# A change to a kernel

A Trainium2 kernel in raw Bass. Each change is traced through the code before it is run; then its result is given, and at the end why.

## The inputs

The reference program's inputs, by name, type and shape:

~~~text
x: float32 [8, 128, 256]
ctx_2048: float32 [8, 128, 256]
mask_BxSxS2_ff0: float32 [8, 128, 128]
mask_BxS2_bk0: bool [8, 128]
g_xattn: float32 [4]
g_ffn: float32 [4]
L0_xattn_ssm_kernel: float32 [16, 256]
L0_xattn_D: float32 [16]
L0_ffn_router_w: float32 [32, 256]
L0_ffn_e_bias: float32 [32]
L0_ffn_W_gate: float32 [32, 256, 128]
L0_ffn_W_up: float32 [32, 256, 128]
L0_ffn_W_down: float32 [32, 128, 256]
L0_ffn_shared_gate: float32 [256, 256]
L0_ffn_shared_up: float32 [256, 256]
L0_ffn_shared_down: float32 [256, 256]
L1_xattn_Wq: float32 [256, 256]
L1_xattn_bq: float32 [256]
L1_xattn_Wkv: float32 [256, 512]
L1_xattn_bkv: float32 [512]
L1_xattn_Wp: float32 [256, 256]
L1_xattn_bp: float32 [256]
L1_ffn_router_w: float32 [16, 256]
L1_ffn_router_bias: float32 [16]
L1_ffn_Wu: float32 [16, 256, 128]
L1_ffn_Wg: float32 [16, 256, 128]
L1_ffn_Wd: float32 [16, 128, 256]
L1_ffn_Su: float32 [1, 256, 256]
L1_ffn_Sg: float32 [1, 256, 256]
L1_ffn_Sd: float32 [1, 256, 256]
L2_xattn_Wq: float32 [256, 256]
L2_xattn_bq: float32 [256]
L2_xattn_Wk: float32 [256, 256]
L2_xattn_bk: float32 [256]
L2_xattn_Wv: float32 [256, 256]
L2_xattn_bv: float32 [256]
L2_ffn_gate_w: float32 [1024, 256]
L2_ffn_gate_b: float32 [1024]
L2_ffn_val_w: float32 [1024, 256]
L2_ffn_val_b: float32 [1024]
L2_ffn_out_w: float32 [256, 1024]
L2_ffn_out_b: float32 [256]
L3_ffn_Wg: float32 [256, 8]
L3_ffn_w1: float32 [8, 256, 1024]
L3_ffn_w2: float32 [8, 1024, 256]
~~~

## The kernel

This version passes the check below. Parts that the changes do not touch are left out, as marked.

~~~python
from contextlib import ExitStack
import concourse.bass as bass
from concourse import mybir
P = 128
NT = 8
T = P * NT
D = 256
DC = D // P
LN_EPS = 1e-5
MAGIC = 12582912.0
F32 = mybir.dt.float32
BF16 = mybir.dt.bfloat16
# ... lines 13 to 20 left out
class Chain:
    def __init__(self, eng, sem):
        self.eng, self.sem, self.n = eng, sem, 0
    def mark(self, ins):
        self.n += 1
        return ins.then_inc(self.sem, 1)
    def wait(self):
        self.eng.wait_ge(self.sem, self.n)
    def step(self, ins):
        self.mark(ins)
        self.wait()
def build(nc, A, out):
    ctx = ExitStack()
    sems = {}
    def sem(name):
        if name not in sems:
            sems[name] = ctx.enter_context(nc.semaphore(name))
        return sems[name]
    def sb(name, shape, dt=F32):
        return ctx.enter_context(nc.sbuf_tensor(name, shape, dt))
    with ctx:
        psum = ctx.enter_context(nc.psum_tensor("psum", [P, 8 * 512], F32))
        bank = [psum[:, i * 512:(i + 1) * 512] for i in range(8)]
        x = sb("x", [P, NT, D])
        xn = sb("xn", [P, NT, D])
        xnT = sb("xnT", [P, DC, T])
        ctok = sb("ctok", [P, NT, D])
        cT = sb("cT", [P, DC, T])
# ... lines 49 to 56 left out
        mv = sb("mv", [P, NT, 2])
        std = sb("std", [P, NT])
        rstd = sb("rstd", [P, NT])
        newt = sb("newt", [P, NT])
        var_eps = sb("var_eps", [P, NT])
        both = sb("both", [P, ARENA + WRING])
        arena = both[:, 0:ARENA]
        wring = both[:, ARENA:ARENA + WRING]
        class Region:
            def __init__(self, buf, size):
                self.buf, self.at, self.size = buf, 0, size
# ... lines 68 to 98 left out
        def merge_stats(seq):
            if unmerged:
                seq.wait()
            for t in unmerged:
                seq.mark(nc.vector.bn_aggr(mv[:, t, :], stats[:, t, :]))
            unmerged.clear()
        def tile_stats(seq, tiles):
            merge_stats(seq)
# ... lines 107 to 138 stand in the diff
        def transpose_T(pe, src, blocks, before_tile=None):
            for half in range(2):
                for t in range(4):
                    if before_tile:
                        before_tile(half * 4 + t)
                    for c in range(DC):
                        last = nc.tensor.transpose(bank[2 * half + c][:, t * P:(t + 1) * P],
                                                   src[:, half * 4 + t, c * P:(c + 1) * P], ident[:])
# ... lines 147 to 153 stand in the diff
        cTr = r.f32(DC, T)
        flip = r.f32(P)
# ... lines 156 to 162 left out
        def l0x_sync(sp):
            sp.dma_start(ctok[:], A["ctx"].rearrange("b s d -> s b d")).then_inc(sem("ctx_loaded"), 16)
# ... lines 165 to 170 left out
        def l0x_scalar(act):
# ... lines 172 to 175 left out
            evacuate_T(act, cT, sem("cT_blocks"), sem("cT_ready"), 0)
# ... lines 177 to 208 left out
        def l0x_tensor(pe):
            pe.wait_ge(sem("ident_ready"), 3)
            pe.wait_ge(sem("ctx_loaded"), 16)
            transpose_T(pe, ctok, sem("cT_blocks"))
# ... lines 213 to 218 left out
            pe.wait_ge(sem("xnT_ready"), 4)
# ... lines 220 to 236 left out
        def l0x_vector(dve, seq):
            ln_vector(dve, seq, 0)
            dve.wait_ge(sem("xnT_ready"), 4)
            for h in range(H0):
# ... lines 241 to 244 left out
                for c in range(DC):
                    q = xnT[:, c, :].rearrange("p (b s) -> p b s", b=NT)[:, :, h * HD0:(h + 1) * HD0]
# ... lines 247 to 254 left out
            dve.wait_ge(sem("tg_ready"), 1)
            for t in range(0, NT, 2):
# ... lines 257 to 262 stand in the diff
                                                        x[:, t:t + 2, :].rearrange("p a d -> p (a d)"),
                                                        ALU.mult, ALU.add))
            seq.wait()
            tile_stats(seq, (NT - 2, NT - 1))
        def added_up(before, **counts):
            return {what: before.get(what, 0) + n for what, n in counts.items()}
        class Moe:
            BIG = 8192.0
            def __init__(self, name, E, K, C, gate, rows_buf, r, stores, earlier=None):
                self.name, self.E, self.K, self.C, self.gate = name, E, K, C, gate
                self.slots = E * C
                self.y_done = 16 * stores
                self.before = earlier.totals() if earlier else {}
                self.blocks = self.slots // P
                self.part = 4 * ((self.blocks + 11) // 12)
                assert self.slots % P == 0
                self.x_dram = nc.dram_tensor(f"{name}_x_dram", [self.slots + K * T, D], F32)
                self.y_dram = nc.dram_tensor(f"{name}_y_dram", [self.slots, D], F32)
                self.rows = rows_buf
                self.rowsT = r.f32(DC, self.slots)
                self.weight = r.f32(NT, E)
                self.sel = r.f32(NT, E)
                self.selb = r.bf16(NT, E)
                self.keep = r.f32(NT, E)
                self.code = r.f32(NT, E)
                self.wkeep = r.f32(NT, E)
                self.code8 = r.f32(NT, 8)
                self.kcode = r.f32(NT, K)
                self.kept = r.f32(NT, K)
                self.slot = r.f32(NT, K)
                self.idx_f = r.f32(NT, K)
                self.match = r.f32(NT, K, E)
                self.kweight = r.f32(NT, K)
                self.gathered = r.f32(8, D)
                self.code_base = sb(f"{name}_code_base", [P, E])
                self.spare = sb(f"{name}_spare", [P, NT, K])
                self.idx_to = sb(f"{name}_idx_to", [P, NT, K], I32)
                self.idx_from = sb(f"{name}_idx_from", [P, NT, K], I32)
            def sem(self, what):
                return sem(f"moe_{what}")
            def wait(self, eng, what, n):
                eng.wait_ge(self.sem(what), n + self.before.get(what, 0))
# ... lines 305 to 309 left out
            def clear_rows(self, sp):
                sp.wait_ge(sem("small_consts"), 1)
                sp.dma_start(self.x_dram[0:self.slots, :].rearrange("(g p) d -> p g d", p=P),
                             bcast(zeros[:], 1, self.blocks)).then_inc(self.sem("cleared"), 16)
# ... lines 314 to 318 left out
            def positions_tensor(self, pe, ps):
                E = self.E
# ... lines 321 to 328 left out
            def slots_vector(self, dve, seq, ps):
                E, K = self.E, self.K
# ... lines 331 to 351 left out
            def scatter_gpsimd(self, pool):
                self.wait(pool, "idx_ready", 2)
                self.wait(pool, "cleared", 16)
                for t in range(NT):
                    for k in range(self.K):
                        nc.gpsimd.indirect_dma_start(
                            out=self.x_dram[:, :], out_offset=bass.IndirectOffsetOnAxis(ap=self.idx_to[:, t, k:k + 1], axis=0),
                            in_=xn[:, t, :], in_offset=None).then_inc(self.sem("scattered"), 16)
            def load_rows_sync(self, sp):
                self.wait(sp, "scattered", 16 * NT * self.K)
                rows = self.x_dram[0:self.slots, :].rearrange("(g p) d -> p g d", p=P)
                for n in range(3):
                    some = slice(self.part * n, min(self.part * (n + 1), self.blocks))
                    sp.dma_start(self.rows[:, some, :], rows[:, some, :]).then_inc(self.sem(f"part{n}_loaded"), 16)
            def rows_tensor(self, pe):
                n = 0
                for g0 in range(0, self.blocks, 4):
                    self.wait(pe, f"part{g0 // self.part}_loaded", 16)
# ... lines 370 to 416 left out
        class Dense:
            def __init__(self, name, n, gate, w, loaded, hid, scratch, scale=None, earlier=0, ends=False):
                self.name, self.n, self.gate, self.w, self.loaded = name, n, gate, w, loaded
                self.hid, self.scratch, self.scale, self.earlier = hid, scratch, scale, earlier
                self.ends = ends
            def sem(self, what):
                return sem(f"dense_{what}")
            def wait(self, eng, what, n):
                per_chunk = 4 if what in ("down_done", "x_added") else 2
                eng.wait_ge(self.sem(what), n + per_chunk * self.earlier)
# ... lines 427 to 451 left out
            def tensor(self, pe):
                for m in range(self.n + 1):
                    if m < self.n:
                        self.up_tensor(pe, m)
                    if m:
                        self.down_tensor(pe, m - 1)
# ... lines 458 to 465 left out
            def vector(self, dve, seq):
# ... lines 467 to 474 left out
                def down(m):
                    for v in range(4 * m, 4 * m + 4):
# ... lines 477 to 488 left out
                        else:
                            for i in range(2):
                                ins = nc.vector.scalar_tensor_tensor(x[:, t + i, :], bank[4 + v % 4][:, i * D:(i + 1) * D],
# ... lines 492 to 509 left out
        before = sb("before", [P, P], BF16)
# ... lines 511 to 566 left out
        def l0f_gpsimd2(pool):
            moe0.scatter_gpsimd(pool)
# ... lines 569 to 577 stand in the diff
            last.then_inc(sem("router0_done"), 1)
            moe0.positions_tensor(pe, bank[5])
# ... lines 580 to 638 left out
        def l0f_vector(dve, seq):
# ... lines 640 to 672 left out
            moe0.wait(dve, "rowsT_ready", (moe0.blocks + 3) // 4 * DC)
# ... lines 674 to 708 left out
        wq2 = sb("wq2", [P, DC, D])
# ... lines 710 to 760 left out
        def l1x_sync(sp):
            sp.wait_ge(sem("small_consts"), 4)
            for dst, src in ((wq2[:], A["l1_wq"].rearrange("(c p) n -> p c n", p=P)),
# ... lines 764 to 769 left out
                sp.dma_start(dst, src).then_inc(sem("l1x_loaded"), 16)
# ... lines 771 to 796 left out
        def turned2(eng, n):
            if turned_by_tensor(n):
                eng.wait_ge(sem("rT2_by_scalar"), tensor_turns(n + 1))
            else:
                by_dma = sum(not turned_by_tensor(m) for m in range(n % RSLOTS2, n + 1, RSLOTS2))
                eng.wait_ge(sem(f"rT2_ready{n % RSLOTS2}"), 16 * by_dma)
# ... lines 803 to 808 left out
        def pair_copied(eng, n):
            eng.wait_ge(sem("qkT2_ready"), n + 1)
            if n >= H2 // 2:
                eng.wait_ge(sem("qT2_ready"), n + 1 - H2 // 2)
        def l1x_values_tensor(pe):
            pe.wait_ge(sem("l1x_loaded"), L1X_LOADS)
            for f in range(DC):
                for half in range(2):
                    for c in range(DC):
                        last = nc.tensor.matmul(bank[2 * f + half], wkv2[:, c, D + f * P:D + (f + 1) * P],
                                                cT[:, c, half * 512:(half + 1) * 512], start=(c == 0), stop=(c == DC - 1))
# ... lines 820 to 827 stand in the diff
                    if t % 2:
                        last.then_inc(sem("qk2_done"), 1)
            def turn_pairs(src, numbers):
                for n in numbers:
                    if n >= 4:
                        pair_copied(pe, n - 4)
                    for t in range(NT):
                        last = nc.tensor.transpose(bf(4 + n % 4)[:, t * P:(t + 1) * P],
                                                   src[:, t, 2 * (n % 8):2 * (n % 8) + 2, :].rearrange("p a b -> p (a b)"), identb[:])
                    last.then_inc(sem("qkT2_blocks"), 1)
            project(4, cT, wkv2[:, :, 0:D])
# ... lines 839 to 846 stand in the diff
                for c in range(DC):
                    last = nc.tensor.transpose(bf(t // 4)[:, (t % 4 * DC + c) * P:(t % 4 * DC + c + 1) * P],
# ... lines 849 to 872 left out
            def values(n):
# ... lines 874 to 878 left out
                dst = bank[6][:, (h % GH2 * NT + t) * HD2:(h % GH2 * NT + t + 1) * HD2]
# ... lines 880 to 897 left out
            for t in range(NT):
                ps = bank[4 + t // 2][:, t % 2 * D:(t % 2 + 1) * D]
# ... lines 900 to 953 left out
        def l1x_values_vector(dve, seq):
# ... lines 955 to 961 left out
            nc.vector.tensor_scalar(vi2, vT2, MAGIC, None, ALU.subtract).then_inc(sem("vi2_ready"), 1)
        def take2(dve, seq, j, dst, first, n, banks=4):
# ... lines 964 to 969 left out
        def steps2(seq, src, am, s, inv, scale):
            seq.step(nc.vector.tensor_reduce(am, src.rearrange("p t (h d) -> p (t h) d", h=H2), AX.X, ALU.max, apply_absolute_value=True))
            seq.step(nc.vector.tensor_scalar(s, am, scale / 127.0, 1e-8, ALU.mult, ALU.max))
            seq.step(nc.vector.reciprocal(inv, s))
            if scale != 1.0:
                seq.step(nc.vector.tensor_scalar(inv, inv, scale, None, ALU.mult))
        def times2(src, by):
            v3 = src.rearrange("p t (h d) -> p (t h) d", h=H2)
            return nc.vector.tensor_tensor(v3, v3, bcast(by, 2, HD2), ALU.mult)
        def round2(src):
            flat = src.rearrange("p t d -> p (t d)")
            return nc.vector.tensor_scalar(flat, flat, MAGIC, MAGIC, ALU.add, ALU.subtract)
        def combine0_vector(dve, seq):
            k3 = kf2.rearrange("p t (h d) -> p (t h) d", h=H2)
            ka = ka2.rearrange("p t h r -> p (t h) r")
            def part(i):
                dve.wait_ge(sem("ka2_high"), i + 1)
                dve.wait_ge(sem("kd2_ready"), i + 1)
                return nc.vector.tensor_tensor(k3 if i == 0 else ka[:, :, 2 * HD2:3 * HD2], k3,
                                               ka[:, :, i * HD2:(i + 1) * HD2], ALU.subtract)
            meanwhile = (
                (2, lambda: seq.mark(nc.vector.memset(ka[:, :, 3 * HD2:ROWS], 0.0))),
                (4, lambda: take2(dve, seq, 1, kf2, 4, 0)),
                (8, lambda: steps2(seq, kf2, amk2, sk2, isk2, 1.0)),
                (13, lambda: seq.step(times2(kf2, isk2))),
# ... lines 995 to 1001 stand in the diff
                step()
                done = n
            moe0.combine_vector(dve, done, seq=seq)
        def l1x_vector(dve, seq):
            ln_vector(dve, seq, 2)
            for half in range(2):
                four, some = slice(4 * half, 4 * half + 4), slice(4 * half * H2, (4 * half + 4) * H2)
                qf = qf2[:, four, :]
# ... lines 1010 to 1013 left out
                nc.vector.tensor_copy(qa2[:, four, :, 0:3 * HD2].rearrange("p t h (a d) -> p (t h) a d", a=3),
# ... lines 1015 to 1025 left out
            def scale_out(g):
                dve.wait_ge(sem("e2_ready"), GH2 * NT * (g + 1))
                seq.step(nc.vector.reciprocal(rz2[:, g * GH2:(g + 1) * GH2, :], zs2[:, g * GH2:(g + 1) * GH2, :]))
# ... lines 1029 to 1041 left out
            scale_out(H2 // GH2 - 1)
            for b in range(4):
# ... lines 1044 to 1049 stand in the diff
                                                        ALU.mult, ALU.add))
            seq.wait()
            tile_stats(seq, (NT - 2, NT - 1))
        def small_softmax_vector(dve, seq, n, E, ps, shifted, probs, mx, total):
            dve.wait_ge(sem("router_logits"), n)
            lg = ps[:, 0:NT * E].rearrange("p (t e) -> p t e", t=NT)
            seq.step(nc.vector.tensor_reduce(mx, lg, AX.X, ALU.max))
            nc.vector.tensor_tensor(shifted, lg, bcast(mx, 2, E), ALU.subtract).then_inc(sem("router_shifted"), 1)
            dve.wait_ge(sem("router_exp"), n)
            seq.step(nc.vector.tensor_reduce(total, probs, AX.X, ALU.add))
            seq.step(nc.vector.reciprocal(total, total))
            seq.step(nc.vector.tensor_tensor(probs, probs, bcast(total, 2, E), ALU.mult))
# ... lines 1062 to 1069 stand in the diff
            last.then_inc(sem("router_logits"), 1)
        E3, K3, WN3 = 16, 2, 768
        rw3 = sb("rw3", [P, DC, E3])
        rbias3 = sb("rbias3", [P, E3])
        W3_AT = ARENA + 13 * WN3 - E3 * WN3
        w3 = both[:, W3_AT:W3_AT + E3 * WN3]
# ... lines 1076 to 1081 left out
        probs3 = r.f32(NT, E3)
        shifted3 = r.f32(NT, E3)
        mx3 = r.f32(NT)
        total3 = r.f32(NT)
        val3 = r.f32(NT, E3 + 8)
        top3 = r.f32(NT, 8)
        rep3 = r.f32(NT, E3 + 8)
        sel3 = r.f32(NT, E3)
        selb3 = r.bf16(NT, E3)
        weight3 = r.f32(NT, E3)
        code3 = r.f32(NT, E3)
        code3_8 = r.f32(NT, 8)
        kcode3 = r.f32(NT, K3)
        match3 = r.f32(NT, K3, E3)
# ... lines 1096 to 1110 left out
        class Grouped:
            PARTS = ((0, 3), (3, 15), (15, NB3))
            def __init__(self, earlier):
                self.before = earlier.totals()
                self.x_dram = nc.dram_tensor("grouped_x_dram", [NB3 * P, D], F32)
                self.y_dram = nc.dram_tensor("grouped_y_dram", [NB3 * P, D], F32)
            def sem(self, what):
                return sem(f"moe_{what}")
            def wait(self, eng, what, n):
                eng.wait_ge(self.sem(what), n + self.before.get(what, 0))
# ... lines 1121 to 1125 left out
        def block_wait(eng, what, n):
            eng.wait_ge(sem(f"block_{what}"), E0 + n)
        def l1f_sync(sp):
            sp.wait_ge(sem("small_loaded"), 16 * 3)
            sp.dma_start(rw3[:], A["l1_router"].rearrange("(c p) e -> p c e", p=P)).then_inc(sem("small_loaded"), 16)
            sp.dma_start(rbias3[:], A["l1_rbias"].rearrange("(o n) -> o n", o=1).to_broadcast([P, E3])).then_inc(sem("small_loaded"), 16)
        def l1f_sync2(sp):
# ... lines 1133 to 1135 left out
            for n in range(H2 * NT):
                if not turned_by_tensor(n):
                    l1x_turn_sync(sp, n)
                if n % 8 == 3:
                    some = slice(n // 8 * 2, min(n // 8 * 2 + 2, NB3))
# ... lines 1141 to 1144 left out
            for m in range(2):
                sp.dma_start(sh3[:, m, :], A["l1_experts"][E3 + m]).then_inc(sem("shared3_loaded"), 16)
            moe3.wait(sp, "scattered", 16 * NT * K3)
            for n, (lo, hi) in enumerate(moe3.PARTS):
                sp.dma_start(rows3[:, lo:hi, :], rows[:, lo:hi, :]).then_inc(moe3.sem(f"part{n}_loaded"), 16)
            for b in range(NB3):
                block_wait(sp, "y_ready", b + 1)
# ... lines 1152 to 1160 stand in the diff
            nc.tensor.matmul(ps[:, 0:NT * E3], before[:], selb3.rearrange("p t e -> p (t e)"),
                             start=True, stop=False, skip_group_check=True)
            for j in range(NT):
                last = nc.tensor.matmul(ps[:, (j + 1) * E3:(NT + 1) * E3], onesb[:], bcast(selb3[:, j, :], 1, NT - j),
# ... lines 1165 to 1171 left out
            starts = [pe.value_load(w3_offset[0:1, b:b + 1], min_val=0, max_val=(E3 - 1) * WN3) for b in range(NB3)]
            pe.wait_ge(sem("w3_loaded"), 16 * E3)
            def turn_rows(b):
                for n, (lo, hi) in enumerate(moe3.PARTS):
                    if b == lo:
                        moe3.wait(pe, f"part{n}_loaded", 16)
# ... lines 1178 to 1235 left out
        def l1f_vector(dve, seq):
# ... lines 1237 to 1247 left out
            seq.step(nc.vector.reciprocal(total3, total3))
            seq.step(nc.vector.scalar_tensor_tensor(weight3, weight3, tg[:, 5:6], bcast(total3, 2, E3), ALU.mult, ALU.mult))
            moe3.wait(dve, "pos_ready", 1)
            pos = bank[5][:, 0:NT * E3].rearrange("p (t e) -> p t e", t=NT)
            count = bank[5][:, NT * E3:(NT + 1) * E3]
            first, second = scan3[:, 0, :], scan3[:, 1, :]
            seq.step(nc.vector.tensor_scalar(first[:, 8:], count, 63.5, 1.0 / P, ALU.add, ALU.mult))
            seq.step(nc.vector.tensor_scalar(first[:, 8:], first[:, 8:], MAGIC, MAGIC, ALU.add, ALU.subtract))
            for shift in (1, 2, 4, 8):
                seq.step(nc.vector.tensor_tensor(second[:, 8:], first[:, 8:], first[:, 8 - shift:8 + E3 - shift], ALU.add))
                first, second = second, first
            seq.step(nc.vector.tensor_scalar(base3, first[:, 7:7 + E3], -float(P), Moe.BIG, ALU.mult, ALU.add))
            seq.step(nc.vector.scalar_tensor_tensor(code3, pos, -1.0, bcast(base3, 1, NT), ALU.mult, ALU.add))
            seq.step(nc.vector.tensor_tensor(code3, code3, sel3, ALU.mult))
            for t in range(NT):
                seq.mark(nc.vector.max(code3_8[:, t, :], code3[:, t, :]))
# ... lines 1264 to 1267 left out
            seq.step(nc.vector.tensor_tensor(ended3[0:1], bcast(first[0:1, 8:], 1, NB3), bcast(block_no[:], 2, E3), ALU.is_le))
            seq.step(nc.vector.tensor_reduce(owner3[0:1], ended3[0:1], AX.X, ALU.add))
            nc.vector.tensor_scalar(w3_offset[:], owner3[0:1], E3 - 1.0, float(WN3), ALU.min, ALU.mult).then_inc(sem("map3_ready"), 1)
            seq.step(nc.vector.tensor_tensor(match3, bcast(code3, 2, K3), bcast(kcode3, 3, E3), ALU.is_equal))
# ... lines 1272 to 1277 stand in the diff
                    if b >= 2:
                        block_wait(dve, "h_turned", b - 1)
# ... lines 1280 to 1290 left out
            for n in range(NT * K3):
# ... lines 1292 to 1295 left out
                nc.vector.scalar_tensor_tensor(x[:, t, :], rows3[:, n, :], kweight3[:, t, k:k + 1], x[:, t, :],
                                               ALU.mult, ALU.add).then_inc(moe3.sem("added"), 1)
# ... lines 1298 to 1305 stand in the diff
            for t in range(NT):
                for k in range(K3):
                    nc.gpsimd.indirect_dma_start(
                        out=moe3.x_dram[:, :], out_offset=bass.IndirectOffsetOnAxis(ap=idx3[:, t, k:k + 1], axis=0),
                        in_=xn[:, t, :], in_offset=None).then_inc(moe3.sem("scattered"), 16)
# ... lines 1311 to 1318 left out
        wx4 = SH0[:].rearrange("p m n -> p (m n)").rearrange("p (j c n) -> p j c n", j=3, c=DC)
        bqk4 = sb("bqk4", [P, 2, DC])
        HID = 4 * D
# ... lines 1322 to 1329 left out
        biasT5 = r.bf16(2, HID)
# ... lines 1331 to 1336 left out
        qT4 = r.f32(DC, T)
        kT4 = r.f32(DC, T)
        v4 = r.f32(NT, D)
# ... lines 1340 to 1342 left out
        nmax4 = r.f32(NT)
        sum4 = r.f32(NT)
# ... lines 1345 to 1359 stand in the diff
                    if b % 4 == 3:
                        last.then_inc(self.sem("scores_done"), 1)
                for b in range(NT):
                    self.wait(pe, "p_ready", b + 1)
                    last = nc.tensor.transpose(bank[6 + b // 4][:, b % 4 * P:(b % 4 + 1) * P], p4[:, b, :], ident[:])
                    if b % 4 == 3:
                        last.then_inc(self.sem("p_blocks"), 1)
                for b in range(NT):
                    self.wait(pe, "pT_ready", b // 4 + 1)
                    nc.tensor.matmul(bank[b // 2][:, b % 2 * D:(b % 2 + 1) * D], pT4[:, b, :], self.v[:, b, :],
                                     start=True, stop=True).then_inc(self.sem("out_done"), 1)
# ... lines 1371 to 1378 left out
            def vector(self, dve, seq, mask, offset=None, valid=None):
                for i in range(2):
                    four = slice(4 * i, 4 * i + 4)
                    self.wait(dve, "scores_done", i + 1)
                    seq.step(nc.vector.scalar_tensor_tensor(s4[:, four, :], bank[4 + i].rearrange("p (b k) -> p b k", b=4), D ** -0.5,
                                                            mask[:, four, :], ALU.mult, ALU.add if offset is None else ALU.mult))
                    if offset is not None:
                        seq.step(nc.vector.tensor_tensor(s4[:, four, :], s4[:, four, :], offset[:, four, :], ALU.add))
                    nc.vector.tensor_reduce(nmax4[:, four], s4[:, four, :], AX.X, ALU.max, negate=True).then_inc(self.sem("nmax_ready"), 1)
                self.wait(dve, "p_ready", NT)
                seq.step(nc.vector.reciprocal(coef4, sum4))
                seq.step(nc.vector.tensor_scalar(coef4, coef4, tg[:, self.gate:self.gate + 1], None, ALU.mult))
                if valid is not None:
                    seq.step(nc.vector.tensor_tensor(coef4, coef4, valid, ALU.mult))
                for b in range(NT):
# ... lines 1394 to 1406 stand in the diff
                             (mask6u, A["mask6"].rearrange("(o b) k -> o (b k)", o=1).to_broadcast([P, NT * P])),
                             (bqk4[:, 0, :], A["l2_bq"]), (bqk4[:, 1, :], A["l2_bk"]),
                             (bv4[0:1, :], A["l2_bv"].rearrange("(o n) -> o n", o=1))):
                sp.dma_start(dst, src).then_inc(sem("l2x_loaded"), 16)
        def l2x_sync2(sp):
            shared0.wait(sp, "down_done", 8)
            for j, name in enumerate(("l2_wq", "l2_wk", "l2_wv")):
                sp.dma_start(wx4[:, j], A[name].rearrange("(c p) n -> p c n", p=P)).then_inc(sem("l2x_loaded"), 16)
# ... lines 1415 to 1432 stand in the diff
                    last = nc.tensor.matmul(ps, xnT[:, c, t * P:(t + 1) * P], wx4[:, 2, c, :], start=False, stop=(c == DC - 1))
                if t % 2:
                    last.then_inc(sem("v4_done"), 1)
            pe.wait_ge(sem("qk4_ready"), 8)
            pe.wait_ge(sem("v4_ready"), 4)
            attn4.tensor(pe)
# ... lines 1439 to 1448 stand in the diff
                act.wait_ge(sem("v4_done"), b + 1)
                nc.scalar.copy(v4[:, 2 * b:2 * b + 2, :].rearrange("p t d -> p (t d)"), bank[b]).then_inc(sem("v4_ready"), 1)
            attn4.scalar(act)
        def l2x_vector(dve, seq):
# ... lines 1453 to 1455 left out
            attn4.vector(dve, seq, mask4)
# ... lines 1457 to 1473 left out
        invT5 = r.bf16(T)
# ... lines 1475 to 1487 left out
        def l2f_bias_sync(sp):
# ... lines 1489 to 1495 stand in the diff
            sp.wait_ge(sem("l2f_bias_loaded"), 16 * 6)
            for j in range(2):
                for a in range(PARTS5):
                    row = ROWS5 * j + PARTS5 * a
                    sp.dma_start(biasT5[row:row + PARTS5, j, :], bias5_dram[:, j, :]).then_inc(sem("l2f_bias_loaded"), 16)
        BIAS5_LOADS = 16 * 12
        def split3(seq, part, left, src):
            seq.step(nc.vector.tensor_copy(part(0), src))
            seq.step(nc.vector.tensor_tensor(left, src, part(0), ALU.subtract))
            seq.step(nc.vector.tensor_copy(part(1), left))
            seq.step(nc.vector.tensor_tensor(left, left, part(1), ALU.subtract))
# ... lines 1507 to 1514 stand in the diff
            for j, name in enumerate(("l2_gate_w", "l2_val_w", "l2_out_w")):
# ... lines 1516 to 1528 left out
        def ternary_vector(dve, seq):
            dve.wait_ge(sem("gam5_ready"), 1)
            for j in range(3):
                seq.mark(nc.vector.tensor_scalar(w5[:, j, :], w5[:, j, :], igam5[:, j:j + 1], 1.0, ALU.mult, ALU.min))
            seq.wait()
            for j in range(3):
                seq.mark(nc.vector.tensor_scalar(w5[:, j, :], w5[:, j, :], -1.0, MAGIC, ALU.max, ALU.add))
            seq.wait()
            for j in range(3):
                nc.vector.tensor_scalar(w5q[:, j, :], w5[:, j, :], MAGIC, None, ALU.subtract).then_inc(sem("w5q_ready"), 1)
# ... lines 1539 to 1589 left out
        def l2f_scalar(act):
            ln_scalar(act, 5)
            for n in range(2):
# ... lines 1593 to 1598 stand in the diff
                    act.wait_ge(sem("up5_done"), 2 * t + 1)
                    if t >= 2:
# ... lines 1601 to 1612 left out
        def gam_vector(dve, seq):
            dve.wait_ge(sem("wsum_done"), 1)
            seq.step(nc.vector.tensor_scalar(gam5[:], bank[0][:, 0:3], 1.0 / (D * HID), 1e-5, ALU.mult, ALU.max))
# ... lines 1616 to 1624 stand in the diff
                seq.step(nc.vector.reciprocal(igx5[:, four], gx5[:, four]))
                for t in range(4 * half, 4 * half + 4):
                    seq.mark(nc.vector.tensor_scalar(xn[:, t, :], xn[:, t, :], igx5[:, t:t + 1], MAGIC, ALU.mult, ALU.add))
                seq.wait()
                nc.vector.tensor_scalar(xq5[:, four, :], xn[:, four, :], MAGIC, None, ALU.subtract).then_inc(sem("xq5_ready"), 1)
            for j in range(2):
                seq.mark(nc.vector.tensor_scalar(sx5[:, j, :], gx5, gam5[:, j:j + 1], None, ALU.mult))
            for j in range(2):
                seq.mark(nc.vector.tensor_scalar(inv5_f[:, :, j], igx5, igam5[:, j:j + 1], None, ALU.mult))
# ... lines 1634 to 1638 left out
            def hidden(t):
# ... lines 1640 to 1649 left out
                seq.step(nc.vector.reciprocal(igh5[:, i:i + 1], gh5[:, i:i + 1]))
                seq.mark(nc.vector.tensor_scalar(so5[:, t % 4:t % 4 + 1], gh5[:, i:i + 1], gam5[:, 2:3], None, ALU.mult))
# ... lines 1652 to 1657 left out
            def output_end(t):
                dve.wait_ge(sem("y5_ready"), t + 1)
                seq.mark(nc.vector.scalar_tensor_tensor(x[:, t, :], y5[:, t % 2, :], tg[:, 6:7], x[:, t, :], ALU.mult, ALU.add))
            dve.wait_ge(sem("l2f_bias_loaded"), BIAS5_LOADS)
            for t in range(NT + 3):
                if t < NT:
                    hidden(t)
                if t >= 3:
                    output(t - 3)
# ... lines 1667 to 1685 stand in the diff
        def l3x_vector(dve, seq):
            ln_vector(dve, seq, 6)
            dve.wait_ge(sem("mask6_steps"), 2)
            seq.step(nc.vector.tensor_reduce(valid6, mask6, AX.X, ALU.max))
            attn6.vector(dve, seq, mask6, off6, valid6)
        E7, K7, C7, FF7 = 8, 2, 320, 1024
        FC7 = FF7 // P
        JT7 = [(0, P), (P, P), (2 * P, C7 - 2 * P)]
        rw7 = sb("rw7", [P, DC, E7])
# ... lines 1695 to 1697 left out
        moe7 = Moe("moe7", E7, K7, C7, 7, r.f32(E7 * C7 // P, D), r, 0, earlier=moe3)
        probs7 = r.f32(NT, E7)
        shifted7 = r.f32(NT, E7)
        mx7 = r.f32(NT)
        total7 = r.f32(NT)
        val7 = r.f32(NT, E7 + 8)
        top7 = r.f32(NT, 8)
        rep7 = r.f32(NT, E7 + 8)
        h7 = r.f32(2, FC7, C7)
        y7 = r.f32(2, 3, D)
        def l3f_sync(sp):
            sp.wait_ge(sem("small_loaded"), 16 * 5)
            sp.dma_start(rw7[:], A["l3_router"].rearrange("(c p) e -> p c e", p=P)).then_inc(sem("small_loaded"), 16)
            moe7.clear_rows(sp)
        def l3f_sync2(sp):
# ... lines 1713 to 1716 left out
            with sp.Fori(1, E7 // 2) as it:
                for i in range(2):
                    sp.wait_ge(sem("down7_done"), (it - 1) * 6 + 3 * i + 3)
                    sp.dma_start(w7[:, i, :], A["l3_experts"][bass.ds(it * 2 + i, 1)].rearrange("o p n -> p (o n)"))\
# ... lines 1721 to 1729 stand in the diff
                for i in range(2):
                    pe.wait_ge(sem(f"w7_loaded{i}"), (it + 1) * 16)
# ... lines 1732 to 1739 left out
                for i in range(2):
                    pe.wait_ge(sem("h7_ready"), (it * 2 + i + 1) * FC7)
                    for j, (lo, n) in enumerate(JT7):
# ... lines 1743 to 1749 left out
        def l3f_scalar(act):
# ... lines 1751 to 1753 left out
            with act.Fori(0, E7 // 2) as it:
# ... lines 1755 to 1780 left out
        def l3f_gpsimd2(pool):
# ... lines 1782 to 1790 left out
            for i in range(2):
                pool.wait_ge(sem(f"y7_stored{i}"), 32 * (E7 // 2))
# ... lines 1793 to 1795 left out
        def _(sp):
# ... lines 1797 to 1809 left out
            for half in range(2):
                tiles = slice(half * NT // 2, (half + 1) * NT // 2)
                sp.wait_ge(sem("x_final"), half + 1)
                sp.dma_start(out[tiles].rearrange("b s d -> s b d"), x[:, tiles, :]).then_inc(sem("out_stored"), 16)
            sp.wait_ge(sem("out_stored"), 32)
        @block.gpsimd
# ... lines 1816 to 1827 stand in the diff
            l0x_scalar(act)
            l0f_scalar(act)
# ... lines 1830 to 1904 left out
~~~

## The check

Each version is built for the chip and then run in the instruction-level simulator with its race detector on. The run must end, and the outputs must be finite and agree with the reference within bounds. A version can fail by a data race, a semaphore race, a deadlock, NaN or inf, wrong values, a read of memory that it has not written, or a refusal by the build. The simulator fills memory that was never written with NaN and refuses most reads of bytes that still belong to an earlier tile.

## Change 1, to the kernel above

~~~diff
--- before.py
+++ after.py
@@ -107,32 +107,59 @@
             for t in tiles:
                 seq.mark(nc.vector.bn_stats(stats[:, t, :], x[:, t, :]))
             unmerged.extend(tiles)
+        POOL_XN = (1, 3, 5, 6, 7)
+        def xn_ready(eng, k, t):
+            if t >= 4 or k not in POOL_XN:
+                eng.wait_ge(sem("xn_ready"), NT * k - 4 * sum(j < k for j in POOL_XN) + t + 1 - 4 * (k in POOL_XN))
+            else:
+                eng.wait_ge(sem("xn_by_pool"), 4 * POOL_XN.index(k) + t + 1)
+        def ln_begin(dve, seq, half):
+            four = slice(4 * half, 4 * half + 4)
+            merge_stats(seq)
+            seq.wait()
+            nc.vector.tensor_scalar(var_eps[:, four], mv[:, four, 1], LN_EPS, None, ALU.add).then_inc(sem("var_ready"), 1)
+        def ln_finish(dve, seq, k, half):
+            four = slice(4 * half, 4 * half + 4)
+            dve.wait_ge(sem("std_ready"), 2 * k + half + 1)
+            seq.step(nc.vector.reciprocal(rstd[:, four], std[:, four]))
+            seq.step(nc.vector.scalar_tensor_tensor(newt[:, four], rstd[:, four], -0.5, rstd[:, four], ALU.mult, ALU.mult))
+            seq.step(nc.vector.tensor_tensor(newt[:, four], newt[:, four], var_eps[:, four], ALU.mult))
+            root = nc.vector.scalar_tensor_tensor(rstd[:, four], newt[:, four], 1.5, rstd[:, four], ALU.add, ALU.mult)
+            if half == 0 and k in POOL_XN:
+                root.then_inc(sem("rstd_ready"), 1)
+                return
+            seq.step(root)
+            for t in range(4 * half, 4 * half + 4):
+                nc.vector.tensor_scalar(xn[:, t, :], x[:, t, :], mv[:, t, 0:1], rstd[:, t:t + 1],
+                                        ALU.subtract, ALU.mult).then_inc(sem("xn_ready"), 1)
+        def ln_gpsimd(pool, k):
+            pool.wait_ge(sem("rstd_ready"), POOL_XN.index(k) + 1)
+            for t in range(4):
+                nc.gpsimd.tensor_scalar(xn[:, t, :], x[:, t, :], mv[:, t, 0:1], rstd[:, t:t + 1],
+                                        ALU.subtract, ALU.mult).then_inc(sem("xn_by_pool"), 1)
         def ln_vector(dve, seq, k):
             if k == 0:
                 dve.wait_ge(sem("x_loaded"), 16)
-                tile_stats(seq, range(NT))
-            merge_stats(seq)
-            seq.wait()
-            nc.vector.tensor_scalar(var_eps[:], mv[:, :, 1], LN_EPS, None, ALU.add).then_inc(sem("var_ready"), 1)
-            dve.wait_ge(sem("std_ready"), k + 1)
-            seq.step(nc.vector.reciprocal(rstd[:], std[:]))
-            seq.step(nc.vector.scalar_tensor_tensor(newt[:], rstd[:], -0.5, rstd[:], ALU.mult, ALU.mult))
-            seq.step(nc.vector.tensor_tensor(newt[:], newt[:], var_eps[:], ALU.mult))
-            seq.step(nc.vector.scalar_tensor_tensor(rstd[:], newt[:], 1.5, rstd[:], ALU.add, ALU.mult))
-            for t in range(NT):
-                nc.vector.tensor_scalar(xn[:, t, :], x[:, t, :], mv[:, t, 0:1], rstd[:, t:t + 1],
-                                        ALU.subtract, ALU.mult).then_inc(sem("xn_ready"), 1)
+                tile_stats(seq, range(4))
+                ln_begin(dve, seq, 0)
+                tile_stats(seq, range(4, NT))
+                ln_finish(dve, seq, 0, 0)
+            ln_begin(dve, seq, 1)
+            ln_finish(dve, seq, k, 1)
         def ln_scalar(act, k, meanwhile=None):
-            act.wait_ge(sem("var_ready"), k + 1)
-            nc.scalar.activation(std[:], var_eps[:], ACT.Sqrt).then_inc(sem("std_ready"), 1)
-            if meanwhile:
-                meanwhile()
-            if k != 5:
-                evacuate_T(act, xnT, sem("xnT_blocks"), sem("xnT_ready"), turned(k))
+            for half in range(2):
+                act.wait_ge(sem("var_ready"), 2 * k + half + 1)
+                four = slice(4 * half, 4 * half + 4)
+                nc.scalar.activation(std[:, four], var_eps[:, four], ACT.Sqrt).then_inc(sem("std_ready"), 1)
+                if half and meanwhile:
+                    meanwhile()
+                if k != 5 and not (meanwhile and half == 0):
+                    for h in range(half + 1) if meanwhile else (half,):
+                        evacuate_T(act, xnT, sem("xnT_blocks"), sem("xnT_ready"), turned(k), h)
         def turned(k):
             return k if k < 5 else k - 1
-        def evacuate_T(act, dst, blocks, ready, k):
-            for half in range(2):
+        def evacuate_T(act, dst, blocks, ready, k, only=None):
+            for half in range(2) if only is None else (only,):
                 for c in range(DC):
                     act.wait_ge(blocks, 4 * k + 2 * half + c + 1)
                     nc.scalar.copy(dst[:, c, half * 512:(half + 1) * 512], bank[2 * half + c][:]).then_inc(ready, 1)
@@ -147,7 +174,7 @@
                         if t == 3:
                             last.then_inc(blocks, 1)
         def ln_tensor(pe, k):
-            transpose_T(pe, xn, sem("xnT_blocks"), lambda t: pe.wait_ge(sem("xn_ready"), NT * k + t + 1))
+            transpose_T(pe, xn, sem("xnT_blocks"), lambda t: xn_ready(pe, k, t))
         H0, HD0, L = 16, 8, D
         r = Region(arena, ARENA)
         toep = r.f32(H0, L)
@@ -257,6 +284,10 @@
                 if t:
                     seq.wait()
                     tile_stats(seq, (t - 2, t - 1))
+                if t == 4:
+                    ln_begin(dve, seq, 0)
+                if t == 6:
+                    ln_finish(dve, seq, 1, 0)
                 dve.wait_ge(sem("conv_out"), t + 2)
                 seq.mark(nc.vector.scalar_tensor_tensor(x[:, t:t + 2, :].rearrange("p a d -> p (a d)"),
                                                         bank[4 + t // 2][:], tg[:, 0:1],
@@ -569,9 +600,10 @@
             moe0.gather_gpsimd(pool)
         def l0f_tensor(pe):
             ln_tensor(pe, 1)
-            pe.wait_ge(sem("xnT_ready"), 8)
             pe.wait_ge(sem("small_loaded"), 16 * 3)
             for t in range(NT):
+                if t % 4 == 0:
+                    pe.wait_ge(sem("xnT_ready"), 4 + t // 2 + 2)
                 for c in range(DC):
                     last = nc.tensor.matmul(bank[4][:, t * E0:(t + 1) * E0], xnT[:, c, t * P:(t + 1) * P], rw0[:, c, :],
                                             start=(c == 0), stop=(c == DC - 1))
@@ -820,8 +852,10 @@
                     last.then_inc(sem("v2_done"), 1)
             pe.wait_ge(sem("vf2_ready"), 4)
         def l1x_tensor(pe):
-            def project(first, src, w):
+            def project(first, src, w, halves=False):
                 for t in range(NT):
+                    if halves and t % 4 == 0:
+                        pe.wait_ge(sem("xnT_ready"), 8 + t // 2 + 2)
                     for c in range(DC):
                         last = nc.tensor.matmul(bank[first + t // 2][:, t % 2 * D:(t % 2 + 1) * D], src[:, c, t * P:(t + 1) * P],
                                                 w[:, c, :], start=(c == 0), stop=(c == DC - 1))
@@ -839,8 +873,7 @@
             pe.wait_ge(sem("ka2_ready"), 1)
             turn_pairs(ka2, range(4))
             ln_tensor(pe, 2)
-            pe.wait_ge(sem("xnT_ready"), 12)
-            project(0, xnT, wq2[:])
+            project(0, xnT, wq2[:], True)
             turn_pairs(ka2, range(4, H2 // 2))
             pe.wait_ge(sem("qkf2_ready"), 8)
             for t in range(NT):
@@ -995,7 +1028,9 @@
                 (16, lambda: seq.step(round2(kf2))),
                 (19, lambda: times2(kf2, sk2).then_inc(sem("kd2_ready"), 1)),
                 (24, lambda: part(0).then_inc(sem("kd2_ready"), 1)),
-                (29, lambda: part(1).then_inc(sem("ka2_ready"), 1)))
+                (29, lambda: part(1).then_inc(sem("ka2_ready"), 1)),
+                (30, lambda: ln_begin(dve, seq, 0)),
+                (31, lambda: ln_finish(dve, seq, 2, 0)))
             done = 0
             for n, step in meanwhile:
                 moe0.combine_vector(dve, done, n, seq)
@@ -1044,6 +1079,10 @@
                 if b:
                     seq.wait()
                     tile_stats(seq, (2 * b - 2, 2 * b - 1))
+                if b == 2:
+                    ln_begin(dve, seq, 0)
+                if b == 3:
+                    ln_finish(dve, seq, 3, 0)
                 dve.wait_ge(sem("proj2_done"), b + 1)
                 seq.mark(nc.vector.scalar_tensor_tensor(x[:, 2 * b:2 * b + 2, :].rearrange("p a d -> p (a d)"), bank[4 + b],
                                                         tg[:, 1:2], x[:, 2 * b:2 * b + 2, :].rearrange("p a d -> p (a d)"),
@@ -1062,8 +1101,10 @@
         def small_softmax_scalar(act, n, shifted, probs):
             act.wait_ge(sem("router_shifted"), n)
             nc.scalar.activation(probs, shifted, ACT.Exp).then_inc(sem("router_exp"), 1)
-        def router_tensor(pe, E, w, ps):
+        def router_tensor(pe, E, w, ps, k):
             for t in range(NT):
+                if t % 4 == 0:
+                    pe.wait_ge(sem("xnT_ready"), 4 * turned(k) + t // 2 + 2)
                 for c in range(DC):
                     last = nc.tensor.matmul(ps[:, t * E:(t + 1) * E], xnT[:, c, t * P:(t + 1) * P], w[:, c, :],
                                             start=(c == 0), stop=(c == DC - 1))
@@ -1152,9 +1193,8 @@
                 sp.dma_start(moe3.y_dram[b * P:(b + 1) * P, :], y3[:, b, :]).then_inc(moe3.sem("y_stored"), 16)
         def l1f_tensor(pe):
             ln_tensor(pe, 3)
-            pe.wait_ge(sem("xnT_ready"), 16)
             pe.wait_ge(sem("small_loaded"), 16 * 5)
-            router_tensor(pe, E3, rw3, bank[6])
+            router_tensor(pe, E3, rw3, bank[6], 3)
             shared3.up_tensor(pe, 0)
             ps = bank[5]
             moe3.wait(pe, "sel_ready", 1)
@@ -1272,6 +1312,7 @@
             seq.step(nc.vector.tensor_tensor(match3, match3, bcast(weight3, 2, K3), ALU.mult))
             seq.step(nc.vector.tensor_reduce(kweight3, match3, AX.X, ALU.add))
             shared3.vector(dve, seq)
+            bias5_vector(dve, seq)
             for b in range(NB3 + 2):
                 if b < NB3:
                     block_wait(dve, "silu_done", b + 1)
@@ -1298,8 +1339,12 @@
                 if k:
                     moe3.wait(dve, "added", n + 1)
                     tile_stats(seq, (t,))
-            gam_vector(dve, seq)
-            bias5_vector(dve, seq)
+                if n == 1:
+                    gam_vector(dve, seq)
+                if n == 8:
+                    ln_begin(dve, seq, 0)
+                if n == 9:
+                    ln_finish(dve, seq, 4, 0)
         def l1f_gpsimd(pool):
             moe3.wait(pool, "idx_ready", 1)
             moe3.wait(pool, "cleared", 16 * 16)
@@ -1345,15 +1390,18 @@
         coef4 = r.f32(NT)
         valid6 = r.f32(NT)
         class Attention:
-            def __init__(self, name, gate, q, k, v, earlier):
+            def __init__(self, name, gate, q, k, v, earlier, norm):
                 self.name, self.gate, self.q, self.k, self.v, self.earlier = name, gate, q, k, v, earlier
+                self.norm = norm
             def sem(self, what):
                 return sem(f"attn_{what}")
             def wait(self, eng, what, n):
                 per_run = NT if what in ("p_ready", "out_done") else 2
                 eng.wait_ge(self.sem(what), n + per_run * self.earlier)
-            def tensor(self, pe):
+            def tensor(self, pe, halves=None):
                 for b in range(NT):
+                    if halves is not None and b % 4 == 0:
+                        pe.wait_ge(sem("xnT_ready"), halves + b // 2 + 2)
                     for c in range(DC):
                         last = nc.tensor.matmul(bank[4 + b // 4][:, b % 4 * P:(b % 4 + 1) * P], self.q[:, c, b * P:(b + 1) * P],
                                                 self.k[:, c, b * P:(b + 1) * P], start=(c == 0), stop=(c == DC - 1))
@@ -1394,13 +1442,17 @@
                     if b and b % 2 == 0:
                         seq.wait()
                         tile_stats(seq, (b - 2, b - 1))
+                    if b == 4:
+                        ln_begin(dve, seq, 0)
+                    if b == 6:
+                        ln_finish(dve, seq, self.norm, 0)
                     self.wait(dve, "out_done", b // 2 * 2 + 2)
                     seq.mark(nc.vector.scalar_tensor_tensor(x[:, b, :], bank[b // 2][:, b % 2 * D:(b % 2 + 1) * D], coef4[:, b:b + 1],
                                                             x[:, b, :], ALU.mult, ALU.add))
                 seq.wait()
                 tile_stats(seq, (NT - 2, NT - 1))
-        attn4 = Attention("attn4", 2, qT4, kT4, v4, 0)
-        attn6 = Attention("attn6", 3, xnT[:], cT[:], ctok[:], 1)
+        attn4 = Attention("attn4", 2, qT4, kT4, v4, 0, 5)
+        attn6 = Attention("attn6", 3, xnT[:], cT[:], ctok[:], 1, 7)
         def l2x_sync(sp):
             block_wait(sp, "y_ready", NB3)
             for dst, src in ((mask4, A["mask4"].rearrange("b q k -> q b k")),
@@ -1415,18 +1467,18 @@
         L2X_LOADS = 16 * 8
         def l2x_tensor(pe):
             ln_tensor(pe, 4)
-            pe.wait_ge(sem("xnT_ready"), 20)
             pe.wait_ge(sem("l2x_loaded"), L2X_LOADS)
-            for j in range(2):
-                for f in range(DC):
-                    for half in range(2):
+            for half in range(2):
+                pe.wait_ge(sem("xnT_ready"), 16 + 2 * half + 2)
+                for j in range(2):
+                    for f in range(DC):
                         for c in range(DC):
                             last = nc.tensor.matmul(bank[4 * j + 2 * f + half], wx4[:, j, c, f * P:(f + 1) * P],
                                                     xnT[:, c, half * 512:(half + 1) * 512], start=(c == 0), stop=(c == DC - 1))
                         last.then_inc(sem("qk4_done"), 1)
             for t in range(NT):
                 if t % 2 == 0:
-                    pe.wait_ge(sem("qk4_ready"), t // 2 + 1)
+                    pe.wait_ge(sem("qk4_ready"), (1, 5, 2, 6)[t // 2])
                 ps = bank[t // 2][:, t % 2 * D:(t % 2 + 1) * D]
                 nc.tensor.matmul(ps, first_row[:], bv4[:], start=True, stop=False)
                 for c in range(DC):
@@ -1439,10 +1491,10 @@
         def l2x_scalar(act):
             ln_scalar(act, 4)
             act.wait_ge(sem("l2x_loaded"), L2X_LOADS)
-            for j, dst in enumerate((qT4, kT4)):
-                for f in range(DC):
-                    for half in range(2):
-                        act.wait_ge(sem("qk4_done"), 4 * j + 2 * f + half + 1)
+            for half in range(2):
+                for j, dst in enumerate((qT4, kT4)):
+                    for f in range(DC):
+                        act.wait_ge(sem("qk4_done"), 4 * half + 2 * j + f + 1)
                         nc.scalar.activation(dst[:, f, half * 512:(half + 1) * 512], bank[4 * j + 2 * f + half], ACT.Identity,
                                              bias=bqk4[:, j, f:f + 1]).then_inc(sem("qk4_ready"), 1)
             for b in range(4):
@@ -1489,7 +1541,7 @@
             for j in range(2):
                 sp.dma_start(bias5[:, j, :], A[("l2_gate_b", "l2_val_b")[j]].rearrange("(p n) -> p n", p=P)).then_inc(sem("l2f_bias_loaded"), 16)
         def l2f_sync(sp):
-            sp.wait_ge(sem("bias5_split"), 2)
+            sp.wait_ge(sem("bias5_split"), 3)
             for i in range(PARTS5):
                 sp.dma_start(bias5_dram[i].rearrange("j (p n) -> p j n", p=P), bias5_parts[:, i]).then_inc(sem("l2f_bias_loaded"), 16)
             sp.dma_start(bout5, A["l2_out_b"].rearrange("(o n) -> o n", o=1).to_broadcast([P, D])).then_inc(sem("l2f_bias_loaded"), 16)
@@ -1507,8 +1559,6 @@
             return nc.vector.tensor_copy(part(2), left)
         def bias5_vector(dve, seq):
             dve.wait_ge(sem("l2f_bias_loaded"), 32)
-            seq.mark(nc.vector.memset(invT5, 0.0))
-            nc.vector.memset(biasT5, 0.0).then_inc(sem("bias5_split"), 1)
             split3(seq, lambda i: bias5_parts[:, i], bias5_left[:], bias5[:]).then_inc(sem("bias5_split"), 1)
         def l2f_sync2(sp):
             block_wait(sp, "y_ready", NB3)
@@ -1593,6 +1643,7 @@
                 act.wait_ge(sem("xqT5_blocks"), n + 1)
                 nc.scalar.copy(xqT5[:, :, n * 512:(n + 1) * 512], bf(n).rearrange("p (c t) -> p c t", c=DC)).then_inc(sem("xqT5_ready"), 1)
             act.wait_ge(sem("xqT5_blocks"), 3)
+            act.wait_ge(sem("bias5_split"), 3)
             nc.scalar.copy(invT5[0:2 * ROWS5, :], bf(2)[0:2 * ROWS5, :]).then_inc(sem("xqT5_ready"), 1)
             for t in range(NT + 2):
                 if t < NT:
@@ -1616,9 +1667,9 @@
             nc.vector.reciprocal(igam5[:], gam5[:]).then_inc(sem("gam5_ready"), 1)
         def l2f_vector(dve, seq):
             ln_vector(dve, seq, 5)
-            dve.wait_ge(sem("xn_ready"), NT * 6)
             dve.wait_ge(sem("gam5_ready"), 1)
             for half in range(2):
+                xn_ready(dve, 5, 4 * half + 3)
                 four = slice(4 * half, 4 * half + 4)
                 seq.step(nc.vector.tensor_reduce(gx5[:, four], xn[:, four, :], AX.X, ALU.max, apply_absolute_value=True))
                 seq.step(nc.vector.tensor_scalar(gx5[:, four], gx5[:, four], 1e-5, 1.0 / 127.0, ALU.max, ALU.mult))
@@ -1667,19 +1718,24 @@
                 if t >= 4:
                     seq.wait()
                     tile_stats(seq, (t - 4,))
+                if t == 7:
+                    ln_begin(dve, seq, 0)
+                if t == 8:
+                    ln_finish(dve, seq, 6, 0)
                 if t >= 3:
                     output_end(t - 3)
             seq.wait()
             tile_stats(seq, (NT - 1,))
         def l3x_gpsimd(pool):
+            nc.gpsimd.memset(invT5, 0.0).then_inc(sem("bias5_split"), 1)
+            nc.gpsimd.memset(biasT5, 0.0).then_inc(sem("bias5_split"), 1)
             pool.wait_ge(sem("l2x_loaded"), L2X_LOADS)
             nc.gpsimd.tensor_copy(mask6.rearrange("p b k -> p (b k)"), mask6u).then_inc(sem("mask6_steps"), 1)
             pool.wait_ge(sem("mask6_steps"), 1)
             nc.gpsimd.tensor_scalar(off6, mask6, -1.0, 1e30, ALU.add, ALU.mult).then_inc(sem("mask6_steps"), 1)
         def l3x_tensor(pe):
             ln_tensor(pe, 6)
-            pe.wait_ge(sem("xnT_ready"), 24)
-            attn6.tensor(pe)
+            attn6.tensor(pe, 20)
         def l3x_scalar(act):
             ln_scalar(act, 6)
             attn6.scalar(act)
@@ -1721,9 +1777,8 @@
                       .then_inc(sem(f"w7_loaded{i}"), 16)
         def l3f_tensor(pe):
             ln_tensor(pe, 7)
-            pe.wait_ge(sem("xnT_ready"), 28)
             pe.wait_ge(sem("small_loaded"), 16 * 6)
-            router_tensor(pe, E7, rw7, bank[4])
+            router_tensor(pe, E7, rw7, bank[4], 7)
             moe7.positions_tensor(pe, bank[5])
             moe7.rows_tensor(pe)
             with pe.Fori(0, E7 // 2) as it:
@@ -1816,12 +1871,16 @@
         def _(pool):
             l0x_gpsimd(pool)
             l0f_gpsimd(pool)
+            ln_gpsimd(pool, 1)
             l0f_gpsimd2(pool)
             l1x_gpsimd(pool)
             l1x_rounds_gpsimd(pool)
+            ln_gpsimd(pool, 3)
             l1f_gpsimd(pool)
             l3x_gpsimd(pool)
             l3f_gpsimd(pool)
+            for k in (5, 6, 7):
+                ln_gpsimd(pool, k)
             l3f_gpsimd2(pool)
         @block.scalar
         def _(act):
~~~

### Trace

1. Hunks in order.
 - 107: layernorm split into `ln_begin`/`ln_finish` halves. `xn` tiles 0-3 go to Pool for `k` in `POOL_XN`. New semaphores are `rstd_ready` and `xn_by_pool`; `var_ready`/`std_ready` step by 2 per norm. ACT sets `std` and evacuates per half.
 - 147: `ln_tensor` waits through `xn_ready()`.
 - 257, 995, 1044, 1298, 1394, 1667: half-0 norms inside the residual loops (k = 1, 2, 3, 4, 5/7, 6).
 - 569, 820, 839, 1062, 1152, 1721: routers and `project` wait `xnT_ready` per half; banks 4, 0-3, 6, 4.
 - 1272, 1298: `bias5_vector` before the block loop; `gam_vector` at n == 1 (bank 0).
 - 1345: `norm` argument and `halves` waits, banks 4-5.
 - 1415, 1439: q/k projections reordered half-first, all 8 banks, `qk4_done`, `qk4_ready`.
 - 1489, 1507, 1593, 1667: `bias5_split` becomes 3, with the memsets on Pool.
 - 1616: l2f waits per half.
 - 1816: Pool's `ln_gpsimd` calls.

2. Do the counts in `xn_ready` match the increments? DVE gives 8 for k = 0, 4 for k = 1 (total 12), 8 for k = 2 (20), 4 for k = 3 (24), 8 for k = 4 (32), then 4 each. The formula at k=1,t=4 gives 8+5-4 = 9; at k=2,t=0 it gives 16-4+1 = 13; at k=4,t=0 it gives 32-8+1 = 25; at k=7,t=4 it gives 56-16+5-4 = 41, against a prior total of 40. Pool: k=5,t=3 gives 4*2+4 = 12. All agree.

3. `var_ready`/`std_ready`: ACT waits `2 * k + half + 1`, and DVE raises it once per half, in that order. `ln_finish` reads `var_eps` after `std_ready`, which ACT raised after seeing `var_ready`, so that read is ordered.

4. Is a tile in half 0 final when its statistics are taken? In l0x, t == 4 runs `tile_stats` for tiles 2, 3 and `ln_begin` then merges them. In l2f, t == 7 has tile 3. In l1f, n == 7 gives tile 3 and n == 8 merges it. In `combine0`, steps 30 and 31 depend on K of moe0, whose value and loop are left out.

5. Can Pool overwrite `xn` too early? For k = 1 it waits `rstd_ready`, raised by DVE after `xnT_ready` 4, so the k = 0 transposes are over. The scatter of moe0 waits `idx_ready`, which comes after the router, and so after the transposes that waited `xn_by_pool`. The same chain holds for k = 3 and k = 7.

6. PSUM with early half-0 transposes: these go to banks 0 and 1. In attention, DVE at b = 6 has drained banks 0 and 1 (b = 0..3, covered by the `seq.wait()` at b = 4), while banks 2 and 3 are still to read. Half-1 transposes need tiles 4-7, which follow those reads. For k = 3, router bank 6 was read at b = 2, and the `seq.wait()` at b = 3 precedes `ln_finish`. No overlap arises.

7. `project(0, xnT, wq2[:], True)`: at t = 0 the wait is 8+0+2 = 10, so ACT has emptied banks 0 and 1; t = 0..3 write banks 0 and 1 only. At t = 4 the wait is 12, then banks 2 and 3 are written. Here the bank numbers follow the half.

8. The q/k projection in `l2x_tensor` for k = 4: does its bank also follow the half? The transposes write `bank[2 * half + c]`, so half 1 is in banks 2 and 3. ACT evacuates half 0 (banks 0, 1), raising `xnT_ready` from 16 to 18; after `var_ready` 10, the Sqrt and `xnT_blocks` 19 it copies bank 2 (making 19), then bank 3 (20).
 - PE first issues all of `ln_tensor(pe, 4)`, half 1 included. It then runs `pe.wait_ge(sem("xnT_ready"), 16 + 2 * half + 2)`, which is 18 at half = 0.
 - With half = 0, `bank[4 * j + 2 * f + half]` takes j=0,f=0 → bank 0; j=0,f=1 → bank 2; j=1,f=0 → bank 4; j=1,f=1 → bank 6.
 - Bank 2 still holds the half-1, c = 0 transpose until `xnT_ready` is 19. PE's wait is 18, and the wait for 20 comes only at half = 1, after the write.

9. Does another line order that write behind ACT's copy? Between the last transpose and the matmul on bank 2, PE waits on `l2x_loaded` and `xnT_ready` 18 only. `l2x_loaded` is raised by DMAs waiting on `y_ready` and `down_done`; the printed lines give it no link to this ACT copy. `xnT_ready` 18 is met before the half-1 tiles are even normalised. `ln_scalar(act, 4)` has no `meanwhile`, so ACT really raises 18 early. The deleted wait for 20 was what covered banks 2 and 3. So the matmul's write to `bank[2]` with `start` and ACT's `nc.scalar.copy(dst[:, c, ...], bank[2])` are unordered over the full bank. The Trainium skill's PSUM page says a TensorE write and a ScalarE access to one bank and quadrant at the same time is a collision, not arbitrated by the hardware. PE has only the bank-0 pair of matmuls between the two, so overlap is also likely in time.

10. The rest of that block: `qk4_done` is waited at `4 * half + 2 * j + f + 1`, matching PE's order. `(1, 5, 2, 6)` matches banks 0, 1, 2, 3 emptied as numbers 1, 5, 2, 6. The score matmuls of `attn6.tensor(pe, 20)` use banks 4 and 5, clear of the transposes.

11. `bias5_split`: one DVE and two Pool increments make 3, and all consumers wait 3. Could `l2f_sync` now block? Its old count was also reached only after the gathers, so its place in the queue is already behind the block stores. `bias5_vector` before the block loop needs `l2f_bias_sync` early in the sync queue; that order is left out, as is the aliasing of `biasT5`/`invT5`. `l2f_bias_sync` itself starts with no wait.

12. `gam_vector` at n == 1 reads bank 0 before the `ln_finish` at n == 9 lets PE transpose there. DVE's order and `seq.step` close it.

13. Ranking: the unseen places (K of moe0, sync order) stay unproved. The unordered write of bank 2 in l2x is shown by printed lines alone and exists on every schedule. The forecast is a data race on PSUM bank 2 between PE's q projection and ACT's evacuation of the second half of `xnT`.

Verdict before the run: it fails with a data race (chance of passing: 4 in 100).

### Result

The version failed with a data race.

~~~text
PsumBankConflict: PSUM bank conflict (core 0): Activation READ(psum) and the earlier PE WRITE(psum) both use PSUM bank 2, partitions 0-31, and nothing orders them: the earlier instruction is PE instruction #3400 and engine Activation is only synchronized with PE instructions through #3395.
Prior Instruction I-7904 :  PE Matmult out=[dt.float32@psum_set+1024:[[4096, 128], [1, 512]]] in=[dt.float32@xnT_set+1024:[[2048, 128], [1, 512]], dt.float32@sh0_set+384:[[1536, 128], [1, 128]]] start_tensor_calc=False stop_tensor_calc=True tile_size=(128, 128) tile_position=(0, 0)  update:S[qk4_done]++1
Current Instruction I-2721 : ACT TensorCopy wait:S[xnT_blocks]>=19 out=[dt.float32@xnT_set+512:[[2048, 128], [1, 512]]] in=[dt.float32@psum_set+1024:[[4096, 128], [1, 512]]]  update:S[xnT_ready]++1
~~~

## Trying a fix

Steps 8 and 9 found it. The message's `psum_set+1024` is bank 2; `sh0_set+384` and `xnT_set+1024` mark PE's j=0, f=1, c=1, half=0 matmul, and ACT waits `xnT_blocks` 19. Banks must follow the half in both loops, as `project` does.

~~~diff
--- before.py
+++ after.py
@@ -1474,10 +1474,10 @@
                     for f in range(DC):
                         for c in range(DC):
-                            last = nc.tensor.matmul(bank[4 * j + 2 * f + half], wx4[:, j, c, f * P:(f + 1) * P],
+                            last = nc.tensor.matmul(bank[4 * j + 2 * half + f], wx4[:, j, c, f * P:(f + 1) * P],
                                                     xnT[:, c, half * 512:(half + 1) * 512], start=(c == 0), stop=(c == DC - 1))
                         last.then_inc(sem("qk4_done"), 1)
             for t in range(NT):
                 if t % 2 == 0:
-                    pe.wait_ge(sem("qk4_ready"), (1, 5, 2, 6)[t // 2])
+                    pe.wait_ge(sem("qk4_ready"), (1, 2, 5, 6)[t // 2])
                 ps = bank[t // 2][:, t % 2 * D:(t % 2 + 1) * D]
                 nc.tensor.matmul(ps, first_row[:], bv4[:], start=True, stop=False)
@@ -1496,5 +1496,5 @@
                     for f in range(DC):
                         act.wait_ge(sem("qk4_done"), 4 * half + 2 * j + f + 1)
-                        nc.scalar.activation(dst[:, f, half * 512:(half + 1) * 512], bank[4 * j + 2 * f + half], ACT.Identity,
+                        nc.scalar.activation(dst[:, f, half * 512:(half + 1) * 512], bank[4 * j + 2 * half + f], ACT.Identity,
                                              bias=bqk4[:, j, f:f + 1]).then_inc(sem("qk4_ready"), 1)
             for b in range(4):
~~~

Half 0 now writes banks 0, 1, 4 and 5, and banks 2 and 3 are written only after `xnT_ready` 20. ACT reads the same banks and frees banks 0 to 3 as numbers 1, 2, 5 and 6, which the new tuple follows. No count total changes. What remains is a second fault in places left out: the aliasing of `invT5` and `biasT5` under the Pool memsets, or the sync queue's order for `bias5_vector`. Neither is shown. Chance of passing: 80 in 100.

The patched version passed the check.

The run confirms that the new bank map clears the conflict and that no other fault shows in the simulator; the patched version was not run on a chip. The patch cures the fault: it adds no wait and gives up no overlap or part of the change. "Banks must follow the half" is too strong: one wait for `xnT_ready` 20 before all projections would also order the write, at the cost of the split. The forecast's aliasing and sync-queue risks were guesses at left-out lines.

## Why change 1 failed

The deciding rule is in both the message and the Trainium skill's PSUM page: two engines on one bank and quadrant must be ordered. In the kernel before the change, `pe.wait_ge(sem("xnT_ready"), 20)` stood before every projection and protected banks 2 and 3. A chip would be harmed: the hardware does not arbitrate, and the transposed values could also be overwritten before the copy.

The trace in hindsight. Steps 8 and 9 decided it. Step 6 is false in one detail: at b = 6 the `seq.wait()` before `ln_finish` also covers b = 4 and 5, so bank 2 is drained too and only bank 3 is still to read; its conclusion stands. Step 4 left K of moe0 open, and its l1f count rests on a left-out line that sets `t` from n. Step 11's sync-queue order and the aliasing of `biasT5` and `invT5` are unprinted too, and its claim about the place of `l2f_sync` is a guess. The patched version leaves all these as they were and passes, so they cause no failure in the simulator. Step 10's `(1, 5, 2, 6)` was right for the failing bank map; the patched version replaces it only because the banks move.

To carry over. When one full wait is split into per-half waits, list the PSUM banks that the first half's consumer writes, and check that none still holds the second half's data waiting for evacuation.
